# A change to a kernel

A Trainium2 kernel in raw Bass. Each change is traced through the code before it is run; then its result is given, and at the end why.

## The inputs

From the reference program:

~~~python
kernel_name = 'mk_dlrm_tower_d1_rec_r8_ae0b7b'
~~~

The reference program's inputs, by name, type and shape:

~~~text
dense_ctx: float32 [2048, 16]
ids: int32 [2048, 27]
tbl_0: float32 [1250, 128]
tbl_1: float32 [1000, 128]
tbl_2: float32 [1250, 128]
tbl_3: float32 [1250, 128]
tbl_4: float32 [1000, 128]
tbl_5: float32 [125000, 128]
tbl_6: float32 [1000, 128]
tbl_7: float32 [1250, 128]
tbl_8: float32 [1000, 128]
tbl_9: float32 [1250, 128]
tbl_10: float32 [1250, 128]
tbl_11: float32 [1250, 128]
tbl_12: float32 [1000, 128]
tbl_13: float32 [1250, 128]
tbl_14: float32 [1250, 128]
tbl_15: float32 [12500, 128]
tbl_16: float32 [12500, 128]
tbl_17: float32 [1000, 128]
tbl_18: float32 [1250, 128]
tbl_19: float32 [1250, 128]
tbl_20: float32 [1250, 128]
tbl_21: float32 [1250, 128]
tbl_22: float32 [1250, 128]
tbl_23: float32 [12500, 128]
tbl_24: float32 [12500, 128]
tbl_25: float32 [12500, 128]
tbl_26: float32 [1250, 128]
W_top1: float32 [367, 512]
b_top1: float32 [512]
W_top2: float32 [512, 256]
b_top2: float32 [256]
W_top3: float32 [256, 1]
~~~

## The kernel

This version passes the check below.

~~~python
import numpy as np
import concourse.bass as bass
from concourse import mybir
from contextlib import ExitStack
P = 128
BATCH, NF, D, ND = 2048, 27, 128, 16
ROWS = [1250, 1000, 1250, 1250, 1000, 125000, 1000, 1250, 1000, 1250, 1250, 1250, 1000, 1250, 1250,
        12500, 12500, 1000, 1250, 1250, 1250, 1250, 1250, 12500, 12500, 12500, 1250]
H1, H2 = 512, 256
NOH = 6
ONEHOT = sorted(range(NF), key=lambda f: ROWS[f])[:NOH]
GATHER = [f for f in range(NF) if f not in ONEHOT]
ORDER = GATHER + ONEHOT
NG = len(GATHER)
KR = 125
KT = [ROWS[f] // KR for f in ONEHOT]
PARTS = 3
PAIR = 2 * P
NPAIR = BATCH // PAIR
FG = 3
TG = NG // FG
GATHERED = 16 * FG
FP = 32
GS = P // 4
GB = 4
NGB = GS // GB
HALF = (NF - 1) // 2
NZ = NF * HALF
ZROW = NF + HALF
NIN = NZ + ND
KC = -(-NIN // P)
LAST = NIN - (KC - 1) * P
def first_layer_rows():
    i, j = np.triu_indices(NF, k=1)
    number = {(int(a), int(b)): n for n, (a, b) in enumerate(zip(i, j))}
    rows = []
    for a in range(NF):
        for k in range(1, HALF + 1):
            x, y = ORDER[a], ORDER[(a + k) % NF]
            rows.append(number[min(x, y), max(x, y)])
    return rows + list(range(NZ, NIN))
def wait(eng, sem, value):
    if not isinstance(value, int) or value > 0:
        eng.wait_ge(sem, value)
def dlrm_tower(nc, ids, ids_t, dense, tables, w1, b1, w2, b2, w3, out):
    fp32, bf16, fp16, i32 = mybir.dt.float32, mybir.dt.bfloat16, mybir.dt.float16, mybir.dt.int32
    ALU, ACT = mybir.AluOpType, mybir.ActivationFunctionType
    ctx = ExitStack()
    with ctx:
        def sb(name, shape, dt):
            return ctx.enter_context(nc.sbuf_tensor(name, shape, dt))
        def sem(name):
            return ctx.enter_context(nc.semaphore(name))
        rows = [sb(f"rows{s}", [P, NG, D], fp32) for s in range(2)]
        emb = sb("emb", [P, 2 * P * FP], fp32)
        emb_g = emb[:, :].rearrange("p (s g q f) -> p s g q f", s=2, g=GS, q=4)
        emb_w = emb[:, :].rearrange("p (s g q f) -> p s f q g", s=2, g=GS, q=4)
        raw = [sb(f"raw{s}", [KR, max(KT), D], fp32) for s in range(2)]
        tab = [sb(f"tab{f}", [KR, PARTS, KT[f], D], bf16) for f in range(NOH)]
        onehot = [sb(f"onehot{f}", [KR, KT[f], PAIR], bf16) for f in range(NOH)]
        idx = [sb(f"idx{s}", [P, NF], i32) for s in range(2)]
        idb = sb("idb", [KR, NOH, PAIR], i32)
        idh = sb("idh", [KR, NOH, PAIR], fp16)
        rown_i = sb("rown_i", [KR, sum(sorted(set(KT)))], i32)
        rown = sb("rown", [KR, sum(sorted(set(KT)))], fp32)
        ident = sb("ident", [P, P], fp32)
        gram = [sb(f"gram{s}", [P, GS, NF], fp32) for s in range(2)]
        zrow = sb("zrow", [P, NF, ZROW], fp32)
        zin = [sb(f"zin{s}", [P, KC * P], fp32) for s in range(2)]
        h0 = sb("h0", [P, KC, PAIR], fp32)
        h1 = sb("h1", [P, H1 // P, PAIR], fp32)
        h2 = sb("h2", [P, H2 // P, PAIR], fp32)
        ysb = sb("ysb", [1, BATCH], fp32)
        w1s = sb("w1s", [P, KC, H1], fp32)
        w2s = sb("w2s", [P, H1 // P, H2], fp32)
        w3s = sb("w3s", [P, H2 // P], fp32)
        b1s = sb("b1s", [P, H1 // P], fp32)
        b2s = sb("b2s", [P, H2 // P], fp32)
        def bank(name):
            return ctx.enter_context(nc.psum_tensor(name, [P, 512], fp32))
        tb = [bank(f"tb{i}") for i in range(2)]
        gb = [bank(f"gb{i}") for i in range(2)]
        xb = [bank(f"xb{i}") for i in range(2)]
        mb = [bank(f"mb{i}") for i in range(2)]
        s_ident = sem("identity_built")
        s_rowi = sem("row_numbers_built")
        s_rown = sem("row_numbers_cast")
        s_zero = sem("pads_zeroed")
        s_idx = [sem(f"ids_loaded{s}") for s in range(2)]
        s_idb = sem("onehot_ids_loaded")
        s_idh = sem("onehot_ids_cast")
        s_free = sem("rows_free")
        s_oh = sem("onehot_made")
        s_raw = [sem(f"table_loaded{s}") for s in range(2)]
        s_hi = sem("table_high")
        s_rest = sem("table_rest")
        s_mid = sem("table_mid")
        s_tab = sem("table_split")
        s_wts = sem("weights_loaded")
        s_rows = [[sem(f"gathered{s}_{g}") for g in range(TG)] for s in range(2)]
        s_t, s_tf = sem("transposed"), sem("transposed_copied")
        s_g = sem("gram_done")
        s_gf = [sem(f"gram_copied{i}") for i in range(2)]
        s_x = [sem(f"x_done{i}") for i in range(2)]
        s_xf = [sem(f"x_copied{i}") for i in range(2)]
        s_m, s_mf = sem("layer_done"), sem("layer_copied")
        s_zt, s_zd, s_z = sem("products_turned"), sem("products_repeated"), sem("inputs_packed")
        s_dense = [sem(f"dense_loaded{s}") for s in range(2)]
        s_out = sem("out_stored")
        X = [0, 0, 1, 0, 1, 0]
        def x_onehot(p, f):
            return p * 4 + [1, 2, 1, 3, 2, 4][f]
        def x1_inputs(p, s):
            return p * 4 + 3 + s
        tcol = {t: sum(x for x in sorted(set(KT)) if x < t) for t in set(KT)}
        block = ctx.enter_context(nc.Block())
        @block.sync
        def _(sp):
            def load_ids(p, s):
                sp.dma_start(idx[s][:, :], ids[bass.ds((p * 2 + s) * P, P), :]).then_inc(s_idx[s], 16)
            def load_onehot_ids(p):
                src = ids_t[:, bass.ds(p * PAIR, PAIR)].rearrange("(o f) b -> o f b", o=1).to_broadcast([KR, NOH, PAIR])
                sp.dma_start(idb[:, :, :], src).then_inc(s_idb, 16)
            def load_dense(p, s):
                wait(sp, s_x[1], x1_inputs(p - 1, s))
                sp.dma_start(zin[s][:, NZ:NIN], dense[bass.ds((p * 2 + s) * P, P), :]).then_inc(s_dense[s], 16)
            def step(p, last):
                load_dense(p, 0)
                if not last:
                    sp.wait_ge(s_idh, p + 1)
                    load_onehot_ids(p + 1)
                    for g in range(TG):
                        sp.wait_ge(s_rows[0][g], (p + 1) * GATHERED)
                    load_ids(p + 1, 0)
                load_dense(p, 1)
                if not last:
                    for g in range(TG):
                        sp.wait_ge(s_rows[1][g], (p + 1) * GATHERED)
                    load_ids(p + 1, 1)
            load_ids(0, 0)
            load_ids(0, 1)
            load_onehot_ids(0)
            for f in range(NOH):
                if f >= 2:
                    sp.wait_ge(s_tab, f - 1)
                src = tables[ONEHOT[f]].rearrange("(p t) d -> p t d", t=KT[f])
                sp.dma_start(raw[f % 2][:, 0:KT[f], :], src).then_inc(s_raw[f % 2], 16)
            sp.dma_start(w1s[:, 0:KC - 1, :], w1[0:(KC - 1) * P, :].rearrange("(c p) n -> p c n", p=P)).then_inc(s_wts, 16)
            sp.dma_start(w1s[0:LAST, KC - 1, :], w1[(KC - 1) * P:NIN, :]).then_inc(s_wts, 16)
            sp.dma_start(w2s[:, :, :], w2.rearrange("(c p) n -> p c n", p=P)).then_inc(s_wts, 16)
            sp.dma_start(w3s[:, :], w3).then_inc(s_wts, 16)
            sp.dma_start(b1s[:, :], b1).then_inc(s_wts, 16)
            sp.dma_start(b2s[:, :], b2).then_inc(s_wts, 16)
            step(0, False)
            with sp.Fori(1, NPAIR - 1) as p:
                step(p, False)
            step(NPAIR - 1, True)
            sp.wait_ge(s_mf, 4 * NPAIR)
            sp.dma_start(out.rearrange("b o -> o b"), ysb[:, :]).then_inc(s_out, 16)
            sp.wait_ge(s_out, 16)
        @block.gpsimd
        def _(pool):
            def gather(p, s):
                pool.wait_ge(s_idx[s], p * 16 + 16)
                for g in range(TG):
                    wait(pool, s_t, (p - 1) * 2 * TG + s * TG + g + 1)
                    pool.sem_inc(s_free, 1)
                    for j in range(FG * g, FG * g + FG):
                        f = GATHER[j]
                        pool.indirect_dma_start(
                            out=rows[s][:, j, :], out_offset=None, in_=tables[f][:, :],
                            in_offset=bass.IndirectOffsetOnAxis(ap=idx[s][:, f:f + 1], axis=0),
                        ).then_inc(s_rows[s][g], 16)
            for t in sorted(set(KT)):
                pool.iota(rown_i[:, tcol[t]:tcol[t] + t], pattern=[[1, t]], base=0, channel_multiplier=t).then_inc(s_rowi, 1)
            pool.memset(ident[:, :], 0.0).then_inc(s_ident, 1)
            pool.wait_ge(s_ident, 1)
            pool.affine_select(out=ident[:, :], in_=ident[:, :], compare_op=ALU.not_equal, fill=1.0, base=0,
                               pattern=[[-1, P]], channel_multiplier=1).then_inc(s_ident, 1)
            for s in range(2):
                gather(0, s)
            with pool.Fori(1, NPAIR) as p:
                for s in range(2):
                    gather(p, s)
        @block.vector
        def _(dve):
            def make_onehot(p, f):
                if f == 0:
                    dve.wait_ge(s_idh, p + 1)
                wait(dve, s_x[X[f]], x_onehot(p - 1, f))
                for t in range(KT[f]):
                    ins = dve.tensor_scalar(onehot[f][:, t, :], idh[:, f, :],
                                            rown[:, tcol[KT[f]] + t:tcol[KT[f]] + t + 1], None, ALU.is_equal)
                ins.then_inc(s_oh, 1)
            def copy_gram(p, s, k):
                dve.wait_ge(s_g, p * 16 + s * NGB + k + 1)
                if k == 1:
                    wait(dve, s_zt, (p - 1) * 2 + s + 1)
                for q in range(4):
                    ins = dve.tensor_copy(
                        gram[s][32 * q:32 * q + 32, GB * k:GB * k + GB, :],
                        gb[1][32 * q:32 * q + 32, 0:GB * 4 * NF].rearrange("p (g c) -> p g c", g=GB)[:, :, NF * q:NF * q + NF])
                ins.then_inc(s_gf[1], 1)
            def pack_inputs(p, s):
                n = p * 2 + s
                dve.wait_ge(s_gf[0], p * 8 + 4 * s + 4)
                dve.wait_ge(s_gf[1], p * 8 + 4 * s + 4)
                wait(dve, s_z, n)
                dve.transpose(zrow[:, :, 0:FP], gram[s][:, :, :].rearrange("p g f -> p f g")).then_inc(s_zt, 1)
                dve.wait_ge(s_zt, n + 1)
                dve.tensor_copy(zrow[:, HALF + 1:NF, NF:ZROW], zrow[:, HALF + 1:NF, 0:HALF]).then_inc(s_zd, 1)
                dve.wait_ge(s_zd, n + 1)
                wait(dve, s_x[1], x1_inputs(p - 1, s))
                flat = zrow[:, :, :].rearrange("p a c -> p (a c)")
                diagonal = bass.AP(tensor=flat.tensor, offset=flat.offset + 1,
                                   ap=[list(flat.ap[0]), [ZROW + 1, NF], [1, HALF]])
                dve.tensor_copy(zin[s][:, 0:NZ].rearrange("p (a k) -> p a k", a=NF), diagonal).then_inc(s_z, 1)
            def step(p, last):
                if not last:
                    for f in range(NOH):
                        make_onehot(p + 1, f)
                for s in range(2):
                    for k in range(1, NGB, 2):
                        copy_gram(p, s, k)
                    pack_inputs(p, s)
            for s in range(2):
                dve.memset(zin[s][:, NIN:KC * P], 0.0)
            dve.memset(emb[:, :].rearrange("p (b f) -> p b f", f=FP)[:, :, NF:FP], 0.0).then_inc(s_zero, 1)
            dve.wait_ge(s_rowi, len(set(KT)))
            dve.tensor_copy(rown[:, :], rown_i[:, :]).then_inc(s_rown, 1)
            dve.wait_ge(s_rown, 1)
            for f in range(NOH):
                make_onehot(0, f)
                w = raw[f % 2][:, 0:KT[f], :]
                dve.wait_ge(s_hi, f + 1)
                dve.tensor_tensor(w, w, tab[f][:, 0, :, :], ALU.subtract).then_inc(s_rest, 1)
                dve.wait_ge(s_mid, f + 1)
                dve.tensor_tensor(tab[f][:, 2, :, :], w, tab[f][:, 1, :, :], ALU.subtract).then_inc(s_tab, 1)
            step(0, False)
            with dve.Fori(1, NPAIR - 1) as p:
                step(p, False)
            step(NPAIR - 1, True)
        @block.scalar
        def _(act):
            def cast_ids(p):
                act.wait_ge(s_idb, p * 16 + 16)
                wait(act, s_oh, p * NOH)
                act.activation(idh[:, :, :], idb[:, :, :], ACT.Copy).then_inc(s_idh, 1)
            def copy_onehot(p, f):
                act.wait_ge(s_x[X[f]], x_onehot(p, f))
                if f == 0:
                    wait(act, s_g, p * 16)
                act.activation(emb_w[:, :, NG + f, :, :], xb[X[f]][:, 0:PAIR].rearrange("p (s q g) -> p s q g", s=2, q=4),
                               ACT.Copy).then_inc(s_xf[X[f]], 1)
            def copy_transposed(p, s, g):
                act.wait_ge(s_t, p * 2 * TG + s * TG + g + 1)
                act.activation(emb_w[:, s, FG * g:FG * g + FG, :, :],
                               tb[(s * TG + g) % 2][:, 0:FG * P].rearrange("p (f q b) -> p f q b", f=FG, q=4), ACT.Copy).then_inc(s_tf, 1)
            def copy_gram(p, s, k):
                act.wait_ge(s_g, p * 16 + s * NGB + k + 1)
                if k == 0:
                    wait(act, s_zt, (p - 1) * 2 + s + 1)
                for q in range(4):
                    ins = act.activation(
                        gram[s][32 * q:32 * q + 32, GB * k:GB * k + GB, :],
                        gb[0][32 * q:32 * q + 32, 0:GB * 4 * NF].rearrange("p (g c) -> p g c", g=GB)[:, :, NF * q:NF * q + NF],
                        ACT.Copy)
                ins.then_inc(s_gf[0], 1)
            def copy_inputs(p, s):
                act.wait_ge(s_x[1], x1_inputs(p, s))
                if s == 0:
                    wait(act, s_m, p * 4 - 2)
                act.activation(h0[:, :, s * P:s * P + P], xb[1][:, 0:KC * P].rearrange("p (c b) -> p c b", c=KC),
                               ACT.Copy).then_inc(s_xf[1], 1)
            def copy_layer(p, u):
                act.wait_ge(s_m, p * 4 + u + 1)
                if u < 2:
                    for c in range(2):
                        ins = act.activation(h1[:, 2 * u + c, :], mb[u][:, c * PAIR:c * PAIR + PAIR], ACT.Relu,
                                             bias=b1s[:, 2 * u + c:2 * u + c + 1])
                elif u == 2:
                    for c in range(2):
                        ins = act.activation(h2[:, c, :], mb[0][:, c * PAIR:c * PAIR + PAIR], ACT.Relu, bias=b2s[:, c:c + 1])
                else:
                    ins = act.activation(ysb[:, bass.ds(p * PAIR, PAIR)], mb[1][0:1, 0:PAIR], ACT.Copy)
                ins.then_inc(s_mf, 1)
            def step(p, first, last):
                copy_onehot(p, 0)
                if not last:
                    cast_ids(p + 1)
                copy_transposed(p, 0, 0)
                copy_transposed(p, 0, 1)
                copy_onehot(p, 1)
                if not first:
                    copy_inputs(p - 1, 1)
                copy_transposed(p, 0, 2)
                copy_transposed(p, 0, 3)
                copy_onehot(p, 2)
                if not first:
                    copy_layer(p - 1, 0)
                    copy_layer(p - 1, 1)
                copy_onehot(p, 3)
                if not first:
                    copy_layer(p - 1, 2)
                copy_transposed(p, 0, 4)
                copy_onehot(p, 4)
                if not first:
                    copy_layer(p - 1, 3)
                copy_transposed(p, 0, 5)
                copy_transposed(p, 0, 6)
                copy_onehot(p, 5)
                copy_transposed(p, 1, 0)
                copy_transposed(p, 1, 1)
                for k in range(0, NGB - 2, 2):
                    copy_gram(p, 0, k)
                    copy_transposed(p, 1, 2 + k // 2)
                copy_gram(p, 0, NGB - 2)
                copy_transposed(p, 1, 5)
                copy_transposed(p, 1, 6)
                for k in range(0, NGB, 2):
                    copy_gram(p, 1, k)
                    if k == NGB // 2:
                        copy_inputs(p, 0)
            cast_ids(0)
            for f in range(NOH):
                w = raw[f % 2][:, 0:KT[f], :]
                act.wait_ge(s_raw[f % 2], 16 * (f // 2 + 1))
                act.activation(tab[f][:, 0, :, :], w, ACT.Copy).then_inc(s_hi, 1)
                act.wait_ge(s_rest, f + 1)
                act.activation(tab[f][:, 1, :, :], w, ACT.Copy).then_inc(s_mid, 1)
            act.wait_ge(s_zero, 1)
            step(0, True, False)
            with act.Fori(1, NPAIR - 1) as p:
                step(p, False, False)
            step(NPAIR - 1, False, True)
            copy_inputs(NPAIR - 1, 1)
            for u in range(4):
                copy_layer(NPAIR - 1, u)
        @block.tensor
        def _(pe):
            def lookup(p, f, first=False):
                pe.wait_ge(s_oh, p * NOH + f + 1)
                if first:
                    pe.wait_ge(s_tab, f + 1)
                wait(pe, s_xf[X[f]], x_onehot(p, f) - 1)
                n = KT[f] * PARTS
                for i in range(n):
                    t, part = divmod(i, PARTS)
                    ins = pe.matmul(xb[X[f]][:, 0:PAIR], tab[f][:, part, t, :], onehot[f][:, t, :],
                                    start=(i == 0), stop=(i == n - 1))
                ins.then_inc(s_x[X[f]], 1)
            def transpose_rows(p, s, g):
                pe.wait_ge(s_rows[s][g], (p + 1) * GATHERED)
                wait(pe, s_tf, p * 2 * TG + s * TG + g - 1)
                for j in range(FG):
                    ins = pe.transpose(tb[(s * TG + g) % 2][:, j * P:j * P + P], rows[s][:, FG * g + j, :], ident[:, :])
                ins.then_inc(s_t, 1)
            def gram_products(p, s, k):
                if k == 0:
                    pe.wait_ge(s_tf, p * 2 * TG + s * TG + TG)
                    pe.wait_ge(s_xf[0], x_onehot(p, NOH - 1))
                    pe.wait_ge(s_xf[1], x_onehot(p, NOH - 2))
                wait(pe, s_gf[k % 2], p * 8 + 4 * s + k // 2)
                for j in range(GB):
                    x = emb_g[:, s, GB * k + j, :, :]
                    ins = pe.matmul(gb[k % 2][:, j * 4 * NF:(j + 1) * 4 * NF], x.rearrange("p q f -> p (q f)"), x[:, :, 0:NF],
                                    start=True, stop=True)
                ins.then_inc(s_g, 1)
            def transpose_inputs(p, s):
                pe.wait_ge(s_z, p * 2 + s + 1)
                pe.wait_ge(s_dense[s], p * 16 + 16)
                wait(pe, s_xf[1], x1_inputs(p, s) - 1)
                for c in range(KC):
                    ins = pe.transpose(xb[1][:, c * P:c * P + P], zin[s][:, c * P:c * P + P], ident[:, :])
                ins.then_inc(s_x[1], 1)
            def layer1(p, u):
                pe.wait_ge(s_xf[1], x1_inputs(p, 1))
                for c in (2 * u, 2 * u + 1):
                    for k in range(KC):
                        n = P if k < KC - 1 else LAST
                        ins = pe.matmul(mb[u][:, (c % 2) * PAIR:(c % 2 + 1) * PAIR], w1s[0:n, k, c * P:c * P + P],
                                        h0[0:n, k, :], start=(k == 0), stop=(k == KC - 1))
                ins.then_inc(s_m, 1)
            def layer2(p):
                pe.wait_ge(s_mf, p * 4 + 2)
                for c in range(H2 // P):
                    for k in range(H1 // P):
                        ins = pe.matmul(mb[0][:, c * PAIR:(c + 1) * PAIR], w2s[:, k, c * P:c * P + P], h1[:, k, :],
                                        start=(k == 0), stop=(k == H1 // P - 1))
                ins.then_inc(s_m, 1)
            def layer3(p):
                pe.wait_ge(s_mf, p * 4 + 3)
                for k in range(H2 // P):
                    ins = pe.matmul(mb[1][0:1, 0:PAIR], w3s[:, k:k + 1], h2[:, k, :], start=(k == 0), stop=(k == H2 // P - 1))
                ins.then_inc(s_m, 1)
            def step(p, first):
                lookup(p, 0, first)
                transpose_rows(p, 0, 0)
                transpose_rows(p, 0, 1)
                lookup(p, 1, first)
                if not first:
                    transpose_inputs(p - 1, 1)
                transpose_rows(p, 0, 2)
                transpose_rows(p, 0, 3)
                lookup(p, 2, first)
                if not first:
                    layer1(p - 1, 0)
                    layer1(p - 1, 1)
                lookup(p, 3, first)
                if not first:
                    layer2(p - 1)
                transpose_rows(p, 0, 4)
                lookup(p, 4, first)
                if not first:
                    layer3(p - 1)
                transpose_rows(p, 0, 5)
                transpose_rows(p, 0, 6)
                lookup(p, 5, first)
                transpose_rows(p, 1, 0)
                transpose_rows(p, 1, 1)
                for k in range(NGB):
                    gram_products(p, 0, k)
                    if k in (1, 3, 5):
                        transpose_rows(p, 1, 2 + k // 2)
                    if k == NGB - 2:
                        transpose_rows(p, 1, 5)
                        transpose_rows(p, 1, 6)
                for k in range(NGB):
                    gram_products(p, 1, k)
                    if k == NGB // 2:
                        transpose_inputs(p, 0)
            pe.wait_ge(s_ident, 2)
            pe.wait_ge(s_zero, 1)
            step(0, True)
            pe.wait_ge(s_wts, 16 * 6)
            with pe.Fori(1, NPAIR) as p:
                step(p, False)
            q = NPAIR - 1
            transpose_inputs(q, 1)
            layer1(q, 0)
            layer1(q, 1)
            layer2(q)
            layer3(q)
def kernel(**inputs):
    from concourse import bacc
    from concourse.bass_utils import run_bass_kernel_spmd
    ids = np.asarray(inputs["ids"])
    arrays = {"ids": ids, "ids_t": ids[:, ONEHOT].T, "dense": inputs["dense_ctx"],
              "w1": np.asarray(inputs["W_top1"])[first_layer_rows()], "b1": np.asarray(inputs["b_top1"]).reshape(-1, P).T,
              "w2": inputs["W_top2"], "b2": np.asarray(inputs["b_top2"]).reshape(-1, P).T,
              "w3": np.asarray(inputs["W_top3"]).reshape(-1, P).T}
    arrays.update({f"tbl_{f}": inputs[f"tbl_{f}"] for f in range(NF)})
    arrays = {k: np.ascontiguousarray(v) for k, v in arrays.items()}
    nc = bacc.Bacc("TRN2", target_bir_lowering=False, num_devices=1)
    ap = {k: nc.dram_tensor(k, v.shape, mybir.dt.from_np(v.dtype), kind="ExternalInput").ap() for k, v in arrays.items()}
    out = nc.dram_tensor("out", (BATCH, 1), mybir.dt.float32, kind="ExternalOutput").ap()
    dlrm_tower(nc, ap["ids"], ap["ids_t"], ap["dense"], [ap[f"tbl_{f}"] for f in range(NF)],
               ap["w1"], ap["b1"], ap["w2"], ap["b2"], ap["w3"], out)
    result = run_bass_kernel_spmd(nc, [arrays], core_ids=[0])
    return result.results[0]["out"]
~~~

## The check

Each version is built for the chip and then run in the instruction-level simulator with its race detector on. The run must end, and the outputs must be finite and agree with the reference within bounds. A version can fail by a data race, a semaphore race, a deadlock, NaN or inf, wrong values, a read of memory that it has not written, or a refusal by the build. The simulator fills memory that was never written with NaN and refuses most reads of bytes that still belong to an earlier tile.

## Change 1, to the kernel above

~~~diff
--- before.py
+++ after.py
@@ -7,17 +7,19 @@
 ROWS = [1250, 1000, 1250, 1250, 1000, 125000, 1000, 1250, 1000, 1250, 1250, 1250, 1000, 1250, 1250,
         12500, 12500, 1000, 1250, 1250, 1250, 1250, 1250, 12500, 12500, 12500, 1250]
 H1, H2 = 512, 256
-NOH = 6
+NOH = 7
 ONEHOT = sorted(range(NF), key=lambda f: ROWS[f])[:NOH]
 GATHER = [f for f in range(NF) if f not in ONEHOT]
 ORDER = GATHER + ONEHOT
 NG = len(GATHER)
 KR = 125
 KT = [ROWS[f] // KR for f in ONEHOT]
-PARTS = 3
+PARTS = 2
+UPPER = -1 << 12
+RING = 4
 PAIR = 2 * P
 NPAIR = BATCH // PAIR
-FG = 3
+FG = 4
 TG = NG // FG
 GATHERED = 16 * FG
 FP = 32
@@ -43,7 +45,7 @@
     if not isinstance(value, int) or value > 0:
         eng.wait_ge(sem, value)
 def dlrm_tower(nc, ids, ids_t, dense, tables, w1, b1, w2, b2, w3, out):
-    fp32, bf16, fp16, i32 = mybir.dt.float32, mybir.dt.bfloat16, mybir.dt.float16, mybir.dt.int32
+    fp32, fp32r, fp16, i32 = mybir.dt.float32, mybir.dt.float32r, mybir.dt.float16, mybir.dt.int32
     ALU, ACT = mybir.AluOpType, mybir.ActivationFunctionType
     ctx = ExitStack()
     with ctx:
@@ -55,9 +57,10 @@
         emb = sb("emb", [P, 2 * P * FP], fp32)
         emb_g = emb[:, :].rearrange("p (s g q f) -> p s g q f", s=2, g=GS, q=4)
         emb_w = emb[:, :].rearrange("p (s g q f) -> p s f q g", s=2, g=GS, q=4)
-        raw = [sb(f"raw{s}", [KR, max(KT), D], fp32) for s in range(2)]
-        tab = [sb(f"tab{f}", [KR, PARTS, KT[f], D], bf16) for f in range(NOH)]
-        onehot = [sb(f"onehot{f}", [KR, KT[f], PAIR], bf16) for f in range(NOH)]
+        raw = sb("raw", [KR, 2, max(KT), D], fp32)
+        upper = sb("upper", [KR, max(KT), D], fp32)
+        tab = [sb(f"tab{f}", [KR, PARTS, KT[f], D], fp32r) for f in range(NOH)]
+        onehot = [sb(f"onehot{b}", [KR, max(KT[b::RING]), PAIR], fp32r) for b in range(RING)]
         idx = [sb(f"idx{s}", [P, NF], i32) for s in range(2)]
         idb = sb("idb", [KR, NOH, PAIR], i32)
         idh = sb("idh", [KR, NOH, PAIR], fp16)
@@ -70,7 +73,7 @@
         h0 = sb("h0", [P, KC, PAIR], fp32)
         h1 = sb("h1", [P, H1 // P, PAIR], fp32)
         h2 = sb("h2", [P, H2 // P, PAIR], fp32)
-        ysb = sb("ysb", [1, BATCH], fp32)
+        ysb = raw[0:1, :, :, :].rearrange("p s t d -> p (s t d)")[:, 0:BATCH]
         w1s = sb("w1s", [P, KC, H1], fp32)
         w2s = sb("w2s", [P, H1 // P, H2], fp32)
         w3s = sb("w3s", [P, H2 // P], fp32)
@@ -92,9 +95,7 @@
         s_free = sem("rows_free")
         s_oh = sem("onehot_made")
         s_raw = [sem(f"table_loaded{s}") for s in range(2)]
-        s_hi = sem("table_high")
-        s_rest = sem("table_rest")
-        s_mid = sem("table_mid")
+        s_up = sem("table_masked")
         s_tab = sem("table_split")
         s_wts = sem("weights_loaded")
         s_rows = [[sem(f"gathered{s}_{g}") for g in range(TG)] for s in range(2)]
@@ -107,11 +108,11 @@
         s_zt, s_zd, s_z = sem("products_turned"), sem("products_repeated"), sem("inputs_packed")
         s_dense = [sem(f"dense_loaded{s}") for s in range(2)]
         s_out = sem("out_stored")
-        X = [0, 0, 1, 0, 1, 0]
+        X = [0, 0, 1, 0, 1, 0, 1]
         def x_onehot(p, f):
-            return p * 4 + [1, 2, 1, 3, 2, 4][f]
+            return p * (5 if X[f] else 4) + [1, 2, 1, 3, 2, 4, 3][f]
         def x1_inputs(p, s):
-            return p * 4 + 3 + s
+            return p * 5 + 4 + s
         tcol = {t: sum(x for x in sorted(set(KT)) if x < t) for t in set(KT)}
         block = ctx.enter_context(nc.Block())
         @block.sync
@@ -142,9 +143,9 @@
             load_onehot_ids(0)
             for f in range(NOH):
                 if f >= 2:
-                    sp.wait_ge(s_tab, f - 1)
+                    sp.wait_ge(s_tab, 2 * f - 2)
                 src = tables[ONEHOT[f]].rearrange("(p t) d -> p t d", t=KT[f])
-                sp.dma_start(raw[f % 2][:, 0:KT[f], :], src).then_inc(s_raw[f % 2], 16)
+                sp.dma_start(raw[:, f % 2, 0:KT[f], :], src).then_inc(s_raw[f % 2], 16)
             sp.dma_start(w1s[:, 0:KC - 1, :], w1[0:(KC - 1) * P, :].rearrange("(c p) n -> p c n", p=P)).then_inc(s_wts, 16)
             sp.dma_start(w1s[0:LAST, KC - 1, :], w1[(KC - 1) * P:NIN, :]).then_inc(s_wts, 16)
             sp.dma_start(w2s[:, :, :], w2.rearrange("(c p) n -> p c n", p=P)).then_inc(s_wts, 16)
@@ -184,12 +185,24 @@
                     gather(p, s)
         @block.vector
         def _(dve):
+            def split_table(f):
+                w, u = raw[:, f % 2, 0:KT[f], :], upper[:, 0:KT[f], :]
+                dve.wait_ge(s_raw[f % 2], 16 * (f // 2 + 1))
+                wait(dve, s_tab, 2 * f)
+                dve.tensor_scalar(u.bitcast(i32), w.bitcast(i32), UPPER, None, ALU.bitwise_and).then_inc(s_up, 1)
+                dve.wait_ge(s_up, f + 1)
+                dve.tensor_tensor(tab[f][:, 1, :, :], w, u, ALU.subtract).then_inc(s_tab, 1)
+                dve.tensor_copy(tab[f][:, 0, :, :], u).then_inc(s_tab, 1)
             def make_onehot(p, f):
                 if f == 0:
                     dve.wait_ge(s_idh, p + 1)
-                wait(dve, s_x[X[f]], x_onehot(p - 1, f))
+                if f >= RING:
+                    dve.wait_ge(s_x[X[f - RING]], x_onehot(p, f - RING))
+                else:
+                    before = f + RING if f + RING < NOH else f
+                    wait(dve, s_x[X[before]], x_onehot(p - 1, before))
                 for t in range(KT[f]):
-                    ins = dve.tensor_scalar(onehot[f][:, t, :], idh[:, f, :],
+                    ins = dve.tensor_scalar(onehot[f % RING][:, t, :], idh[:, f, :],
                                             rown[:, tcol[KT[f]] + t:tcol[KT[f]] + t + 1], None, ALU.is_equal)
                 ins.then_inc(s_oh, 1)
             def copy_gram(p, s, k):
@@ -215,14 +228,20 @@
                 diagonal = bass.AP(tensor=flat.tensor, offset=flat.offset + 1,
                                    ap=[list(flat.ap[0]), [ZROW + 1, NF], [1, HALF]])
                 dve.tensor_copy(zin[s][:, 0:NZ].rearrange("p (a k) -> p a k", a=NF), diagonal).then_inc(s_z, 1)
-            def step(p, last):
+            def step(p, first, last):
+                if not first:
+                    for f in range(RING, NOH):
+                        make_onehot(p, f)
                 if not last:
-                    for f in range(NOH):
-                        make_onehot(p + 1, f)
+                    make_onehot(p + 1, 0)
+                    make_onehot(p + 1, 1)
                 for s in range(2):
                     for k in range(1, NGB, 2):
                         copy_gram(p, s, k)
                     pack_inputs(p, s)
+                if not last:
+                    make_onehot(p + 1, 2)
+                    make_onehot(p + 1, 3)
             for s in range(2):
                 dve.memset(zin[s][:, NIN:KC * P], 0.0)
             dve.memset(emb[:, :].rearrange("p (b f) -> p b f", f=FP)[:, :, NF:FP], 0.0).then_inc(s_zero, 1)
@@ -230,16 +249,15 @@
             dve.tensor_copy(rown[:, :], rown_i[:, :]).then_inc(s_rown, 1)
             dve.wait_ge(s_rown, 1)
             for f in range(NOH):
-                make_onehot(0, f)
-                w = raw[f % 2][:, 0:KT[f], :]
-                dve.wait_ge(s_hi, f + 1)
-                dve.tensor_tensor(w, w, tab[f][:, 0, :, :], ALU.subtract).then_inc(s_rest, 1)
-                dve.wait_ge(s_mid, f + 1)
-                dve.tensor_tensor(tab[f][:, 2, :, :], w, tab[f][:, 1, :, :], ALU.subtract).then_inc(s_tab, 1)
-            step(0, False)
+                if f < RING:
+                    make_onehot(0, f)
+                split_table(f)
+                if f >= RING:
+                    make_onehot(0, f)
+            step(0, True, False)
             with dve.Fori(1, NPAIR - 1) as p:
-                step(p, False)
-            step(NPAIR - 1, True)
+                step(p, False, False)
+            step(NPAIR - 1, False, True)
         @block.scalar
         def _(act):
             def cast_ids(p):
@@ -286,15 +304,12 @@
                 ins.then_inc(s_mf, 1)
             def step(p, first, last):
                 copy_onehot(p, 0)
-                if not last:
-                    cast_ids(p + 1)
                 copy_transposed(p, 0, 0)
                 copy_transposed(p, 0, 1)
                 copy_onehot(p, 1)
                 if not first:
                     copy_inputs(p - 1, 1)
                 copy_transposed(p, 0, 2)
-                copy_transposed(p, 0, 3)
                 copy_onehot(p, 2)
                 if not first:
                     copy_layer(p - 1, 0)
@@ -302,32 +317,28 @@
                 copy_onehot(p, 3)
                 if not first:
                     copy_layer(p - 1, 2)
+                copy_transposed(p, 0, 3)
+                if not last and not first:
+                    cast_ids(p + 1)
+                copy_onehot(p, 4)
+                if not first:
+                    copy_layer(p - 1, 3)
                 copy_transposed(p, 0, 4)
-                copy_onehot(p, 4)
-                if not first:
-                    copy_layer(p - 1, 3)
-                copy_transposed(p, 0, 5)
-                copy_transposed(p, 0, 6)
                 copy_onehot(p, 5)
+                if first:
+                    cast_ids(p + 1)
+                copy_onehot(p, 6)
                 copy_transposed(p, 1, 0)
                 copy_transposed(p, 1, 1)
-                for k in range(0, NGB - 2, 2):
+                for k in range(0, NGB, 2):
                     copy_gram(p, 0, k)
-                    copy_transposed(p, 1, 2 + k // 2)
-                copy_gram(p, 0, NGB - 2)
-                copy_transposed(p, 1, 5)
-                copy_transposed(p, 1, 6)
+                    if k < NGB - 2:
+                        copy_transposed(p, 1, 2 + k // 2)
                 for k in range(0, NGB, 2):
                     copy_gram(p, 1, k)
                     if k == NGB // 2:
                         copy_inputs(p, 0)
             cast_ids(0)
-            for f in range(NOH):
-                w = raw[f % 2][:, 0:KT[f], :]
-                act.wait_ge(s_raw[f % 2], 16 * (f // 2 + 1))
-                act.activation(tab[f][:, 0, :, :], w, ACT.Copy).then_inc(s_hi, 1)
-                act.wait_ge(s_rest, f + 1)
-                act.activation(tab[f][:, 1, :, :], w, ACT.Copy).then_inc(s_mid, 1)
             act.wait_ge(s_zero, 1)
             step(0, True, False)
             with act.Fori(1, NPAIR - 1) as p:
@@ -341,12 +352,12 @@
             def lookup(p, f, first=False):
                 pe.wait_ge(s_oh, p * NOH + f + 1)
                 if first:
-                    pe.wait_ge(s_tab, f + 1)
+                    pe.wait_ge(s_tab, 2 * f + 2)
                 wait(pe, s_xf[X[f]], x_onehot(p, f) - 1)
                 n = KT[f] * PARTS
                 for i in range(n):
                     t, part = divmod(i, PARTS)
-                    ins = pe.matmul(xb[X[f]][:, 0:PAIR], tab[f][:, part, t, :], onehot[f][:, t, :],
+                    ins = pe.matmul(xb[X[f]][:, 0:PAIR], tab[f][:, part, t, :], onehot[f % RING][:, t, :],
                                     start=(i == 0), stop=(i == n - 1))
                 ins.then_inc(s_x[X[f]], 1)
             def transpose_rows(p, s, g):
@@ -401,7 +412,6 @@
                 if not first:
                     transpose_inputs(p - 1, 1)
                 transpose_rows(p, 0, 2)
-                transpose_rows(p, 0, 3)
                 lookup(p, 2, first)
                 if not first:
                     layer1(p - 1, 0)
@@ -409,22 +419,19 @@
                 lookup(p, 3, first)
                 if not first:
                     layer2(p - 1)
+                transpose_rows(p, 0, 3)
+                lookup(p, 4, first)
+                if not first:
+                    layer3(p - 1)
                 transpose_rows(p, 0, 4)
-                lookup(p, 4, first)
-                if not first:
-                    layer3(p - 1)
-                transpose_rows(p, 0, 5)
-                transpose_rows(p, 0, 6)
                 lookup(p, 5, first)
+                lookup(p, 6, first)
                 transpose_rows(p, 1, 0)
                 transpose_rows(p, 1, 1)
                 for k in range(NGB):
                     gram_products(p, 0, k)
                     if k in (1, 3, 5):
                         transpose_rows(p, 1, 2 + k // 2)
-                    if k == NGB - 2:
-                        transpose_rows(p, 1, 5)
-                        transpose_rows(p, 1, 6)
                 for k in range(NGB):
                     gram_products(p, 1, k)
                     if k == NGB // 2:
~~~

### Trace

1. Hunks in diff order.
- Constants: `NOH` 6→7, `PARTS` 3→2, `FG` 3→4, new `UPPER` and `RING`. Derived: `KT` = [8]*6+[10], `NG` = 20, `TG` = 5, `GATHERED` = 64.
- Types: `bf16` is dropped and `fp32r` added.
- Buffers: `raw` becomes one tensor, `upper` is new, `tab` is fp32r, and `onehot` becomes a ring of four fp32r buffers. `ysb` is now a view of `raw`.
- Semaphores: `s_hi`, `s_rest` and `s_mid` go; `s_up` comes.
- `X`, `x_onehot` and `x1_inputs` are renumbered for seven lookups.
- SP: table loads wait on `s_tab` at `2 * f - 2`.
- DVE: `split_table`, ring waits in `make_onehot`, and a new `step` order.
- ACT: table splitting is removed, `cast_ids` moves, copies follow TG = 5.
- PE: `lookup` waits `2 * f + 2`; `step` gains lookup 6 and loses transpose groups 5 and 6.

2. Space, in bytes per partition. The large buffers are rows 20480, emb 32768, raw 10240, upper 5120, tab 59392 (six of 8192 plus 10240) and onehot 34816 (8192+8192+10240+8192). The others are idx 216, idb 7168, idh 3584, rown_i and rown 144, ident 512, gram 6912, zrow 4320, zin 3072, h0 3072, h1 4096, h2 2048, w1s 6144, w2s 4096 and the small vectors 32. The total is 208232. The Trainium skill puts usable SBUF at about 208 KiB, so about 4,600 bytes remain. Rounding the small tensors up to 32 bytes adds 152. It fits, narrowly. In PSUM, `0:FG * P` is 512 fp32 columns, exactly one bank.

3. Does the split race? SP writes `raw[:, f % 2]`, and DVE waits `s_raw[f % 2]` at 16*(f//2+1). The mask writes `upper` and increments `s_up`; DVE waits f+1 before reading it. The subtract and the copy each add 1 to `s_tab`. `wait(dve, s_tab, 2 * f)` keeps the next mask off `upper` until both have finished. SP reloading slot f%2 waits 2f-2, which is table f-2 complete: for f=2 that is 2, for f=6 it is 10. These are ordered.

4. Operand legality. The mask reads and writes 4-byte int32 views in SBUF with an integer immediate. In raw-bit mode, says the Trainium skill, an immediate is a raw 32-bit pattern; how the builder encodes -4096 is not printed. Both lookup operands are fp32r, written under that dtype by DVE, and the output is 256 fp32 columns. No printed line contradicts this, but some builder risk stays open.

5. `ysb` over `raw`: could ACT overwrite table bytes still in use? ACT writes it in `copy_layer(0, 3)` after `s_m` reaches 4. PE issues `layer3(0)` in step 1, after `lookup(0, 6, first)` passed `pe.wait_ge(s_tab, 2 * f + 2)` = 14. Every DVE read of `raw` precedes count 14, and the table DMAs landed before those reads. The chain through PE closes it.

6. Ring reuse. Buffer 0 holds f=0 and 4, buffer 1 holds 1 and 5, buffer 2 holds 2 and 6, buffer 3 holds 3. Writing f=4 waits on `lookup(p, 0)`. Writing (p, 0) waits on `lookup(p-1, 4)`: for p=1 that is `s_x[1]` at 2. Writing (p, 3) waits on `lookup(p-1, 3)`. The order of `s_oh` increments stays 0..6 per pair, so `p * NOH + f + 1` matches.

7. `cast_ids` placement. At p=0 it follows `copy_onehot(0, 5)` and waits `s_oh` at 7, which DVE startup reaches. In startup, `make_onehot(0, 6)` needs lookup (0, 2). That needs `s_oh` 3, `s_tab` 6 and no `s_xf[1]` count, so it proceeds. At a middle p the cast needs `make_onehot(p, 6)`, which waits on lookup (p, 2), and ACT has already copied that. No cycle here.

8. Counts on the two lookup banks, from the new formula. Bank 0 serves f=0,1,3,5 and counts 1,2,3,4 per pair. Bank 1 serves f=2,4,6 and counts 1,2,3, then `copy_inputs(p, 0)` is 4 and `copy_inputs(p, 1)` is 5. `lookup(0, 6)` waits `s_xf[1]` at 2, given by `copy_onehot(0, 4)`. PE and ACT agree up to `transpose_rows(0, 1, 1)`.

9. Which other lines use these counts with a position relative to `NOH`? In `gram_products`, which the diff leaves alone:
`pe.wait_ge(s_xf[0], x_onehot(p, NOH - 1))`
`pe.wait_ge(s_xf[1], x_onehot(p, NOH - 2))`
With NOH=6 these named f=5 (bank 0) and f=4 (bank 1). With NOH=7 they name f=6 and f=5, and X[6]=1 while X[5]=0, so semaphore and number no longer belong together.
At p=0, s=0, k=0 the first asks `s_xf[0]` for x_onehot(0, 6) = 3, which ACT reaches. The second asks `s_xf[1]` for x_onehot(0, 5) = 4.

10. Can `s_xf[1]` reach 4 there? Its increments in ACT step 0 are `copy_onehot(0, 2)`, `(0, 4)` and `(0, 6)`, giving 3. The fourth is `copy_inputs(0, 0)`, which stands after `copy_gram(0, 1, 4)`. It also waits `s_x[1]` at x1_inputs(0, 0) = 4. That count comes from PE `transpose_inputs(0, 0)`, issued after `gram_products(0, 1, 4)`. PE cannot get there while held at `gram_products(0, 0, 0)`.
ACT meanwhile copies transposes (1, 0) and (1, 1), then stops in `copy_gram(0, 0, 0)` on `s_g` at 1. Only PE's first Gram group gives that. DVE makes one-hots (1, 0) and (1, 1) and stops on `s_g` at 2. Nothing else increments `s_xf[1]`, so the cycle is closed on every schedule.

11. The bank 0 wait fails too, later: at p=2 it wants 13, while only 12 copies can precede that Gram. It would never be met in order either, but p=0 stops first.

12. Remaining places: gather waits use `(p - 1) * 2 * TG + s * TG + g + 1`, consistent with TG=5. SP's `load_dense` waits x1_inputs(p-1, s), consistent with five per pair. `rown` has 18 columns, with `tcol` 0 and 8.

13. Weighing. The ring, the split and the `ysb` alias are ordered, and space fits by a small margin. The one certain fault is the stale pairing in `gram_products`: PE waits at the first Gram for a fourth `s_xf[1]` increment that depends on PE's own later work. No race was found before that point. A build refusal over fp32r, the immediate or the tight space is the only earlier alternative, and no printed line supports it. The forecast is a hang in pair 0.

Verdict before the run: it deadlocks (chance of passing: 2 in 100).

### Result

The version deadlocked.

~~~text
DeadlockException: Deadlock detected!
simulate(): machine quiescent with 61 timeline(s) still parked — deadlock:
  core 0 I-1015: parked on SemWait { wait: SyncWait { sync_type: semaphore, id: 127, ant_name: Some("gram_done"), wait_mode: sem_ge_imm, wait_value: Some(1), wait_reg: None }, receive_overhead_ns: 8 }
  core 0 I-1553: parked on SemWait { wait: SyncWait { sync_type: semaphore, id: 133, ant_name: Some("x_copied1"), wait_mode: sem_ge_imm, wait_value: Some(4), wait_reg: None }, receive_overhead_ns: 29 }
[cut]
~~~

## Trying a fix

Steps 9 and 10 found this fault: `x_copied1` is `s_xf[1]`, and value 4 is `x_onehot(0, 5)` in `gram_products`. `gram_done` at 1 is ACT waiting on that same Gram. Each bank's semaphore needs its own last lookup, f=5 for bank 0 and f=6 for bank 1.

~~~diff
--- before.py
+++ after.py
@@ -370,6 +370,6 @@
                 if k == 0:
                     pe.wait_ge(s_tf, p * 2 * TG + s * TG + TG)
-                    pe.wait_ge(s_xf[0], x_onehot(p, NOH - 1))
-                    pe.wait_ge(s_xf[1], x_onehot(p, NOH - 2))
+                    pe.wait_ge(s_xf[0], x_onehot(p, NOH - 2))
+                    pe.wait_ge(s_xf[1], x_onehot(p, NOH - 1))
                 wait(pe, s_gf[k % 2], p * 8 + 4 * s + k // 2)
                 for j in range(GB):
~~~

The Gram now waits for `s_xf[0]` at 4p+4 and `s_xf[1]` at 5p+3. ACT gives both in `copy_onehot(p, 5)` and `copy_onehot(p, 6)`, before its own Gram wait, so the cycle opens and all embedding columns are covered. No space or count changes. Recounting the ring, casts, transposes and layers for later pairs shows no cycle. What the hang hid is the fp32r arithmetic and the `ysb` alias, a modest risk. Chance of passing: 87 in 100.

The patched version passed the check.

The run confirms that the cycle is gone and that the checked outputs stay within bounds; the patched version was not run on a chip. The patch cures the fault and gives up no part of the change. Each wait asks for exactly the last one-hot copy of its bank, so it adds no needless order. The pairing is still written by hand, so another `NOH` or another `X` would need it checked again.

## Why change 1 failed

The rule, from the code: a count from `x_onehot(p, f)` belongs to `s_xf[X[f]]`. In `gram_products` the semaphore is fixed in the text while the count's lookup moves with `NOH`. What protected the two lines before the change was only that, with NOH=6, the last lookup (f=5) lay on bank 0 and the one before it (f=4) on bank 1. With NOH=7 the last two lookups lie on the banks the other way round. A chip would hang as well, since the only instruction that can supply the fourth increment, `copy_inputs(0, 0)`, waits for work that PE issues after the blocked wait (not run).

The trace in hindsight. Right, by the real cause. Steps 9 and 10 decided it, and both hold. Step 11's second fault recounts: at p=2, 13 is wanted against 12 copies. No run shows it, and the patched version removes it too. The build reached simulation, so the doubts of steps 2 and 4 about space and operand legality close for this builder. The pass of the patched version settles the mask immediate and the fp32r lookups for the simulator only.

To carry over. When a change alters the number of lookups and which bank serves each, check every unchanged wait that pairs a hard-coded semaphore with a count indexed from `NOH`, and count the increments that can precede it, in the first pair and in later pairs: the bank 0 wait can be met at p=0 and p=1 and falls short only from p=2.
